# A change to a kernel

A Trainium2 kernel in raw Bass. Each change is traced through the code before it is run; then its result is given, and at the end why.

## The inputs

From the reference program:

~~~python
kernel_name = 'mk_adaln_d1_jaxref_r8_967b26'
~~~

The reference program's inputs, by name, type and shape:

~~~text
L0_attn_x: float32 [1, 2048, 128]
L0_attn_w_qkv: float32 [384, 128]
L0_attn_w_gated: float32 [128, 128]
L0_attn_w_proj: float32 [128, 128]
L0_attn_gn_weight: float32 [128]
L0_attn_gn_bias: float32 [128]
L0_ffn_weight_q: int8 [128, 128]
L0_ffn_weight_scale: float32 [128]
L0_ffn_bias: float32 [128]
L0_c: float32 [1, 128]
L0_wmod: float32 [128, 768]
~~~

## The kernel

This version passes the check below. Parts that the changes do not touch are left out, as marked.

~~~python
from contextlib import ExitStack
import numpy as np
import concourse.bass as bass
from concourse import mybir
F32 = mybir.dt.float32
BF16 = mybir.dt.bfloat16
I32 = mybir.dt.int32
ALU = mybir.AluOpType
ACT = mybir.ActivationFunctionType
AX = mybir.AxisListType
P = 128
T = 2048
C = 128
H, D = 16, 8
L = 32
NJ = P // L
NG = H // NJ
TILES = T // P
GT = 2
GROUPS = TILES // GT
GW = GT * P
NC = GW // L
EARLY = 4
BLOCKS = NJ + 1
LN_EPS = 1e-5
# ... lines 26 to 32 stand in the diff
    _n += _w
CONSTS = _n
def constants():
    gamma = 1.0 - 2.0 ** (-5.0 - np.arange(H))
    half = np.arange(0, D, 2, dtype=np.float32)
    freq = (np.float32(1.0) / np.float32(10000.0) ** (half / np.float32(D))).astype(np.float64)
    step = ((half + 0.4 * D) / (1.4 * D)).astype(np.float64) ** (1.0 / 512.0)
# ... lines 40 to 46 left out
    scale = D ** -0.5
    carry = np.zeros((H, 2, D // 2, H, 2, D // 2))
    for h in range(H):
        for i in range(D // 2):
            cos, sin, by = np.cos(P * freq[i]), np.sin(P * freq[i]), growth[h, i] ** P
            carry[h, 0, i, h, 0, i] = carry[h, 1, i, h, 1, i] = by * cos
            carry[h, 1, i, h, 0, i] = by * sin
            carry[h, 0, i, h, 1, i] = -by * sin
    head_of = p // D
    c = {
        "ident": np.eye(P),
        "ropec": np.concatenate([scale * table(cq, cq), table(ck, ck)], axis=1),
        "ropes": np.concatenate([scale * table(-sq, sq), table(-sk, sk)], axis=1),
        "carry": carry.reshape(P, P),
# ... lines 61 to 67 stand in the diff
    with ExitStack() as ctx:
        def sb(name, shape, dt=F32):
            return ctx.enter_context(nc.sbuf_tensor(name, shape, dt))
        def sem(name):
            return ctx.enter_context(nc.semaphore(name))
        X = sb("X", [P, TILES, C])
        K = sb("K", [P, CONSTS])
# ... lines 75 to 78 left out
        Gn = sb("Gn", [C, 2])
# ... lines 80 to 82 left out
        const = {k: K[:, a:b] for k, (a, b) in AT.items()}
        expo = sb("expo", [P, GT])
# ... lines 85 to 88 left out
        mrow = sb("mrow", [P, 4, C])
# ... lines 90 to 93 left out
        cb1 = sb("cb1", [P, C])
        WpG = sb("WpG", [C, C])
        gscale = sb("gscale", [P, C])
        gbias = sb("gbias", [P, C])
# ... lines 98 to 101 left out
        wpart = sb("wpart", [C, 3, C], BF16)
# ... lines 103 to 106 left out
        XN = sb("XN", [P, 2, GT, C])
        HT = sb("HT", [C, GROUPS, GW])
        SG = sb("SG", [C, T])
        T1 = sb("T1", [P, 2, 2 * C])
        T2 = sb("T2", [P, 2, 2 * C])
        QK = sb("QK", [P, 2, GT, 2 * C])
        VD = sb("VD", [P, 2, GT, NG, NJ, D])
        QT = sb("QT", [C, 2, GW])
        QG = sb("QG", [C, 2, NG, GW])
        KX = sb("KX", [C, 2, NC, NJ, L])
        VX = sb("VX", [P, 2, GT, NJ, NG, NJ, D])
        VB = sb("VB", [P, 2, NJ, GT, C])
        AM = sb("AM", [P, 3, NJ * P])
# ... lines 120 to 146 stand in the diff
        rx = sb("rx", [P, TILES])
# ... lines 148 to 154 stand in the diff
        pQ = [bank("pQ0"), bank("pQ1")]
        pR = bank("pR")
        pK = bank("pK")
        pA = [bank("pA0"), bank("pA1")]
# ... lines 159 to 167 stand in the diff
        mod_loaded = sem("mod_loaded")
        mod_rows_loaded = sem("mod_rows_loaded")
        weights_loaded = sem("weights_loaded")
        out_weights_loaded = sem("out_weights_loaded")
# ... lines 172 to 175 left out
        gates_ready = sem("gates_ready")
# ... lines 177 to 180 left out
        g_psum, g_ready = sem("g_psum"), sem("g_ready")
# ... lines 182 to 186 left out
        vx_low, vx_high = sem("vx_low"), sem("vx_high")
        qg_first = sem("qg_first")
        states_zeroed = sem("states_zeroed")
        kv_psum, states_ready = sem("kv_psum"), sem("states_ready")
# ... lines 191 to 207 stand in the diff
        block = ctx.enter_context(nc.Block())
        @block.sync
        def _(sp):
            def load_x(g):
                sp.dma_start(X[:, GT * g:GT * g + GT, :], x_tiles[:, GT * g:GT * g + GT, :]).then_inc(x_loaded[g], 16)
            load_x(0)
            sp.dma_start(Cc[:], cvec).then_inc(mod_loaded, 16)
            sp.dma_start(Wmod[:, 0:2 * C], wmod[:, 0:2 * C]).then_inc(mod_loaded, 16)
            sp.dma_start(K[:, 0:P], consts[:, 0:P]).then_inc(ident_loaded, 16)
            sp.dma_start(Wqkv[:], wqkv).then_inc(weights_loaded, 16)
            load_x(1)
            sp.dma_start(K[:, P:CONSTS], consts[:, P:CONSTS]).then_inc(consts_loaded, 16)
            sp.dma_start(Wg[:], wgate).then_inc(weights_loaded, 16)
            load_x(2)
            sp.dma_start(Wmod[:, 2 * C:6 * C], wmod[:, 2 * C:6 * C]).then_inc(mod_rows_loaded, 16)
            for g in range(3, GROUPS):
                load_x(g)
            sp.dma_start(Wp[:], wproj).then_inc(out_weights_loaded, 16)
            sp.dma_start(W8[:], wq8).then_inc(out_weights_loaded, 16)
            sp.dma_start(Gn[:, 0:1], gnw).then_inc(out_weights_loaded, 16)
            sp.dma_start(Gn[:, 1:2], gnb).then_inc(out_weights_loaded, 16)
            sp.dma_start(Frow[:, 0, :], wscale.partition_broadcast(P)).then_inc(out_weights_loaded, 16)
            sp.dma_start(Frow[:, 1, :], fbias.partition_broadcast(P)).then_inc(out_weights_loaded, 16)
            def prefix_v(g):
                b = g % 2
                sp.wait_ge(vd_ready, GT * (g + 1))
                if g >= 2:
                    sp.wait_ge(kv_psum, GT * (g - 1))
# ... lines 236 to 240 left out
            def spread_q(g):
                b = g % 2
                sp.wait_ge(qt_ready, g + 1)
                if g == 1:
                    sp.wait_ge(qg_zeroed, 1)
                if g >= 2:
                    sp.wait_ge(y_psum, g - 1)
                for q in range(NG):
                    rows = slice(L * q, L * q + L)
                    sp.dma_start(QG[rows, b, q, :], QT[rows, b, :]).then_inc(qg_loaded[b], 16)
            sp.wait_ge(vb_zeroed, 1)
            prefix_v(0)
            prefix_v(1)
            for g in range(1, GROUPS):
                spread_q(g)
                if g + 1 < GROUPS:
# ... lines 257 to 269 stand in the diff
            pool.memset(expo[:], -0.5)
            pool.memset(rbias[:, 0:1], ROUND)
            pool.memset(rbias[:, 1:2], -ROUND)
            pool.memset(VX[:], 0.0).then_inc(vx_zeroed, 1)
            def ln1_root(g):
                t = slice(GT * g, GT * g + GT)
                pool.wait_ge(ln1_mv, GT * (g + 1))
                pool.tensor_scalar(ve1[:, t], mv1[:, t, 1], LN_EPS, None, ALU.add).then_inc(ln1_ve, 1)
                pool.wait_ge(ln1_ve, g + 1)
                pool.tensor_tensor(rs1[:, t], ve1[:, t], expo[:], ALU.pow).then_inc(ln1_rstd, 1)
            def center(g):
                pool.wait_ge(ln1_rstd, g + 1)
                pool.wait_ge(ht_psum, g - 1)
                for i in range(GT):
                    n = GT * g + i
                    pool.tensor_scalar(XN[:, g % 2, i, :], X[:, n, :], mv1[:, n, 0:1], rs1[:, n:n + 1],
# ... lines 286 to 293 stand in the diff
                    pool.wait_ge(rope_parts, 2 * (n + 1))
                    if g >= 2:
                        pool.wait_ge(kv_psum, GT * (g - 1))
                    pool.tensor_tensor(QK[:, g % 2, i, :], T1[:, n % 2, :], T2[:, n % 2, :], ALU.add)\
                        .then_inc(qk_ready, 1)
            def gate_y(g):
                pool.wait_ge(y_ready, g + 1)
                pool.wait_ge(g_ready, g + 1)
                t = slice(GW * g, GW * g + GW)
                pool.tensor_tensor(SGY[:, t], Y[:, t], SG[:, t], ALU.mult).then_inc(gated_y, 1)
            def gated_weights():
                pool.wait_ge(gate_ready, 2)
                pool.tensor_tensor(gscale[:], Frow[:, 0, :], gate[:, 1, :], ALU.mult).then_inc(prep_step, 1)
                pool.tensor_tensor(WpG[:], Wp[:], gate[:, 0, :], ALU.mult).then_inc(prep_step, 1)
                pool.tensor_tensor(gbias[:], Frow[:, 1, :], gate[:, 1, :], ALU.mult).then_inc(gates_ready, 1)
                pool.wait_ge(prep_step, 1)
                pool.tensor_tensor(wf[:], wf0[:], gscale[:], ALU.mult).then_inc(prep_step, 1)
            def normed_weights():
                pool.wait_ge(prep_step, 2)
                pool.tensor_scalar(WpW[:], WpG[:], Gn[:, 0:1], None, ALU.mult).then_inc(gates_ready, 1)
                pool.tensor_scalar(WpB[:], WpG[:], Gn[:, 1:2], None, ALU.mult).then_inc(gates_ready, 1)
            def split_weights(k):
                part, rest, after = [(0, wf, wf1), (1, wf1, wf2), (2, wf2, None)][k]
                pool.wait_ge(prep_step, 3 + 2 * k)
                ins = pool.tensor_copy(wpart[:, part, :], rest[:])
                if after is None:
                    ins.then_inc(gates_ready, 1)
                else:
                    ins.then_inc(prep_step, 1)
                    pool.wait_ge(prep_step, 4 + 2 * k)
                    pool.tensor_tensor(after[:], rest[:], wpart[:, part, :], ALU.subtract).then_inc(prep_step, 1)
            pool.memset(QG[:, 0], 0.0)
# ... lines 326 to 331 stand in the diff
            add_rotations(1)
            ln1_root(3)
            for g in range(GROUPS):
                if g + 3 < GROUPS:
                    center(g + 3)
                if 1 <= g <= EARLY:
                    gate_y(g - 1)
# ... lines 339 to 344 left out
                if g == 4:
                    normed_weights()
                if g in (5, 6, 7):
# ... lines 348 to 359 stand in the diff
                if g >= 3:
                    pool.wait_ge(u_ready, GT * (g - 2))
# ... lines 362 to 379 stand in the diff
            act.activation(silu_c[:], Cc[:], ACT.Silu).then_inc(silu_ready, 1)
            def norm_in(g):
                act.wait_ge(mcol_ready, 2)
                act.wait_ge(ht_psum, g + 1)
                act.activation(HT[:, g, :], pH[:, 0:GW], ACT.Identity, bias=mcol[:, 0:1], scale=mcol[:, 1:2])\
                    .then_inc(ht_ready, 1)
            def gate_in(g):
                act.wait_ge(g_psum, g + 1)
                act.activation(SG[:, GW * g:GW * g + GW], pH[:, GW:2 * GW], ACT.Silu).then_inc(g_ready, 1)
            def late_gates_in(k):
                act.wait_ge(g_psum, EARLY + 2 * (k + 1))
                t = GW * (EARLY + 2 * k)
                act.activation(SG[:, t:t + 2 * GW], pQ[k][:], ACT.Silu).then_inc(g_ready, 2)
            def spread_k(g):
# ... lines 394 to 397 left out
                for j in range(NJ):
                    act.activation(KX[:, g % 2, :, j, :], pK[:, GW:2 * GW].rearrange("p (n t) -> p n t", t=L), ACT.Copy,
                                   scale=const["jmask"][:, j:j + 1])\
                        .then_inc(kx_ready, 1)
            def spread_v(g):
# ... lines 403 to 408 left out
                for m in range(NJ // 2, NJ):
                    for j in range(NJ):
                        act.copy(VX[L * j:L * j + L, b, :, m, :, j, :], VD[L * m:L * m + L, b, :, :, j, :])\
                            .then_inc(vx_high, 1)
            def keep_q(g):
                act.wait_ge(kt_psum, g + 1)
                if g == 2:
                    act.wait_ge(qg_first, NG)
                if g >= 3:
                    act.wait_ge(qg_loaded[g % 2], 16 * NG * ((g - 1) // 2))
# ... lines 419 to 424 stand in the diff
            keep_q(0)
            spread_k(0)
            spread_v(0)
            for g in range(GROUPS):
# ... lines 429 to 438 left out
                    norm_in(g + 3)
                if g < EARLY:
                    gate_in(g)
# ... lines 442 to 458 stand in the diff
                act.wait_ge(rx_ready, g + 1)
                if g >= 2:
                    act.wait_ge(u_psum, g - 1)
                for i in range(GT):
# ... lines 463 to 502 stand in the diff
        def _(dve):
            def ln1(g):
                dve.wait_ge(x_loaded[g], 16)
                for i in range(GT):
                    n = GT * g + i
                    dve.bn_stats(st1[:, n, :], X[:, n, :]).then_inc(ln1_stats, 1)
                for i in range(GT):
                    n = GT * g + i
                    dve.wait_ge(ln1_stats, n + 1)
                    dve.bn_aggr(mv1[:, n, :], st1[:, n, :]).then_inc(ln1_mv, 1)
            def ln1_apply(g):
                dve.wait_ge(ln1_rstd, g + 1)
                for i in range(GT):
                    n = GT * g + i
                    dve.tensor_scalar(XN[:, g % 2, i, :], X[:, n, :], mv1[:, n, 0:1], rs1[:, n:n + 1],
                                      ALU.subtract, ALU.mult).then_inc(xn_first, 1)
            def rope(g, i):
                dve.wait_ge(consts_loaded, 16)
                n = GT * g + i
                ps = pQ[n % 2]
# ... lines 523 to 525 left out
                dve.tensor_tensor(T1[:, n % 2, :], ps[:, 0:2 * C], const["ropec"], ALU.mult).then_inc(rope_parts, 1)
                by_half = lambda u: u.rearrange("p (h r i) -> p h r i", r=2, i=D // 2)
                dve.tensor_tensor(by_half(T2[:, n % 2, :]), by_half(ps[:, 0:2 * C])[:, :, ::-1, :],
                                  by_half(const["ropes"]), ALU.mult).then_inc(rope_parts, 1)
            def keep_v(g, i):
                b, n = g % 2, GT * g + i
                if i == 0 and g >= 2:
                    dve.wait_ge(vb_loaded[b], 16 * NJ * (g // 2))
                    dve.wait_ge(vx_high, NJ * NJ // 2 * (g - 1))
# ... lines 535 to 553 left out
            def states(n):
                dve.wait_ge(kv_psum, n + 1)
                if n >= 4:
                    dve.wait_ge(y_psum, n // GT - 1)
                dve.tensor_tensor(SC[:, n % 4], pR[:, 0:BLOCKS * L].rearrange("p (k e) -> p k e", e=L),
                                  const["kmask"][:, None, :].to_broadcast([C, BLOCKS, L]), ALU.mult)\
                    .then_inc(states_ready, 1)
            def mask_scores(n):
# ... lines 562 to 564 left out
                dve.tensor_tensor(AM[:, n % 3, :].rearrange("p (m t) -> p m t", t=L),
                                  pA[n % 2][:].rearrange("p (m t) -> p m t", t=L),
                                  const["mask"][:, None, :].to_broadcast([P, NJ * NG, L]), ALU.mult)\
# ... lines 568 to 574 stand in the diff
                    dve.wait_ge(mrow_ready, 1)
                    dve.scalar_tensor_tensor(gate_abs[:], raw, -1.0, raw, ALU.mult, ALU.max).then_inc(mod_step, 1)
                    dve.tensor_scalar(gate_sgn[:], raw, 0.0, 2.0, ALU.is_ge, ALU.mult).then_inc(mod_step, 1)
                elif k == 1:
                    dve.tensor_scalar(cb1[:], mrow[:, 2, :], 1.0, None, ALU.add)
                    dve.wait_ge(mod_step, 3)
                    dve.tensor_scalar(gate_big[:], gate_abs[:], 0.25, None, ALU.max).then_inc(mod_step, 1)
                else:
                    dve.wait_ge(mod_step, 4)
                    dve.scalar_tensor_tensor(gate[:], gate_sgn[:], -1.0, gate_big[:], ALU.add, ALU.mult)\
                        .then_inc(gate_ready, 1)
                    dve.wait_ge(out_weights_loaded, 16 * 6)
                    dve.tensor_copy(wf0[:], W8[:]).then_inc(gate_ready, 1)
# ... lines 588 to 593 left out
            dve.tensor_copy(mcol[:, 0:1], pA[0][:, 0:1]).then_inc(mcol_ready, 1)
            dve.tensor_scalar(mcol[:, 1:2], pA[0][:, 1:2], 1.0, None, ALU.add).then_inc(mcol_ready, 1)
# ... lines 596 to 599 left out
            dve.tensor_scalar(silu_b[:], silu_b[:], silu_c[:], None, ALU.mult).then_inc(silu_rows, 1)
# ... lines 601 to 611 left out
            for g in range(GROUPS):
# ... lines 613 to 617 left out
                if g == 0:
                    dve.wait_ge(mod_psum, 2)
                    dve.tensor_copy(mrow[:], pY[:].rearrange("p (a c) -> p a c", a=4)).then_inc(mrow_ready, 1)
                    spread_v(1)
                else:
                    group_stats(g - 1)
# ... lines 624 to 629 left out
                    states(0)
                states(GT * g + 1)
                if g + 4 < GROUPS:
# ... lines 633 to 692 stand in the diff
                t = slice(GT * g, GT * g + GT)
                dve.wait_ge(amax_ready, g + 1)
                dve.tensor_scalar(xs[:, t], am[:, t], Q_EPS, 1.0 / Q_MAX, ALU.max, ALU.mult).then_inc(xs_ready, 1)
            def inverse(g):
# ... lines 697 to 747 stand in the diff
            def keep_warm(n):
                for _ in range(n):
                    pe.matmul(pA[1][:, 0:P], warm[:], warm[:], start=True, stop=True)
# ... lines 751 to 754 left out
            pe.matmul(pA[0][:, 0:1], Wmod[:, 0:C], silu_c[:], start=True, stop=True)
            pe.matmul(pA[0][:, 1:2], Wmod[:, C:2 * C], silu_c[:], start=True, stop=True).then_inc(mod_psum, 1)
            def transpose_x(g):
# ... lines 758 to 764 left out
                if g >= 4:
                    pe.wait_ge(g_ready, min(g - 3, EARLY))
                for i in range(GT):
                    ins = pe.transpose(pH[:, P * i:P * i + P], XN[:, g % 2, i, :], ident)
                ins.then_inc(ht_psum, 1)
# ... lines 770 to 779 left out
            def project_gate(g):
                pe.wait_ge(ht_ready, min(g + 3, GROUPS))
                if g >= 1:
                    pe.wait_ge(g_ready, g)
                pe.matmul(pH[:, GW:2 * GW], Wg[:], HT[:, g, :], start=True, stop=True).then_inc(g_psum, 1)
            def late_gate(g):
                k, half = (g - EARLY) // 2, (g - EARLY) % 2
                pe.wait_ge(vd_ready, TILES)
                pe.matmul(pQ[k][:, GW * half:GW * half + GW], Wg[:], HT[:, g, :], start=True, stop=True)\
                    .then_inc(g_psum, 1)
            def transpose_qk(g):
                b = g % 2
                if g >= 1:
                    pe.wait_ge(qt_ready, g)
                    pe.wait_ge(kx_ready, NJ * g)
                for i in range(GT):
                    pe.wait_ge(qk_ready, GT * g + i + 1)
                    ins = pe.transpose(pK[:, P * i:P * i + P], QK[:, b, i, 0:C], ident)
                for i in range(GT):
                    ins = pe.transpose(pK[:, GW + P * i:GW + P * i + P], QK[:, b, i, C:2 * C], ident)
                ins.then_inc(kt_psum, 1)
            def chunk_states(g, i):
                b, n = g % 2, GT * g + i
                pe.wait_ge(vb_loaded[b], 16 * NJ * (g // 2 + 1))
# ... lines 804 to 811 left out
                for q in range(NG):
                    ch = slice(L * q, L * q + L)
                    ins = pe.matmul(pR[ch, 0:BLOCKS * L], const["carry"][:, ch],
                                    SC[:, (n - 1) % 4, NJ:BLOCKS, :].to_broadcast([C, BLOCKS, L]),
                                    start=False, stop=True, skip_group_check=True)
                ins.then_inc(kv_psum, 1)
            def scores(g, i):
# ... lines 819 to 821 left out
                for m in range(NJ):
                    t = slice(P * i + L * m, P * i + L * m + L)
                    ins = pe.matmul(pA[n % 2][:, P * m:P * m + P],
                                    KX[:, b, NJ * i + m, :, :].rearrange("p j s -> p (j s)"), QG[:, b, :, t],
                                    start=True, stop=True)
                ins.then_inc(a_psum, 1)
            def times_v(g, i):
                b, n = g % 2, GT * g + i
                pe.wait_ge(a_ready, n + 1)
                for m in range(NJ):
                    k = NJ * i + m
                    for q in range(NG):
                        ins = pe.matmul(pY[L * q:L * q + L, L * k:L * k + L],
# ... lines 835 to 837 left out
                ins.then_inc(y_partial, 1)
            def times_states(g, i):
# ... lines 840 to 842 left out
                for m in range(NJ):
                    k = NJ * i + m
                    for q in range(NG):
                        ins = pe.matmul(pY[L * q:L * q + L, L * k:L * k + L], SC[:, n % 4, m, :],
                                        QG[:, b, q, L * k:L * k + L], start=False, stop=True, skip_group_check=True)
                if i == GT - 1:
                    ins.then_inc(y_psum, 1)
# ... lines 850 to 856 left out
            pe.matmul(pY[:], silu_b[:], Wmod[:, 2 * C:6 * C], start=True, stop=True).then_inc(mod_psum, 1)
# ... lines 858 to 861 left out
            for g in range(GROUPS):
# ... lines 863 to 867 left out
                pe.wait_ge(kx_ready, NJ * (g + 1))
# ... lines 869 to 885 left out
                pe.wait_ge(vx_low, NJ * NJ // 2 * (g + 1))
                pe.wait_ge(vx_high, NJ * NJ // 2 * (g + 1))
# ... lines 888 to 898 left out
                if g + 1 < GROUPS:
                    chunk_states(g + 1, 0)
            def residual(g):
# ... lines 902 to 907 stand in the diff
                    pe.wait_ge(x2_ready, g - 3)
                pe.matmul(pP[b][:, 0:GW], ident, X[:, GT * g:GT * g + GT, :].rearrange("p i c -> p (i c)"),
# ... lines 910 to 916 stand in the diff
                    pe.matmul(dst, SG[:, t], WB[:], start=False, stop=False, skip_group_check=True)
                    ins = pe.matmul(dst, SGY[:, t], WA[:], start=False, stop=True, skip_group_check=True)
                ins.then_inc(proj_psum, 1)
            def transpose_u(g):
                b = g % 2
                pe.wait_ge(u_ready, GT * (g + 1))
                if g >= 2:
                    pe.wait_ge(xq_ready, g - 1)
# ... lines 925 to 978 stand in the diff
def kernel(**inputs):
    import concourse.bacc as bacc
    from concourse.bass_utils import run_bass_kernel_spmd as run
    a = {k: np.asarray(v) for k, v in inputs.items()}
    order = np.arange(C).reshape(H, D // 2, 2).transpose(0, 2, 1).reshape(C)
    rows = np.concatenate([order, C + order, 2 * C + np.arange(C)])
    arrays = {
        "x": a["L0_attn_x"].reshape(T, C),
        "wqkv": a["L0_attn_w_qkv"][rows].T,
        "wgate": a["L0_attn_w_gated"].T,
        "wproj": a["L0_attn_w_proj"].T,
# ... lines 990 to 1005 left out
~~~

## The check

Each version is built for the chip and then run in the instruction-level simulator with its race detector on. The run must end, and the outputs must be finite and agree with the reference within bounds. A version can fail by a data race, a semaphore race, a deadlock, NaN or inf, wrong values, a read of memory that it has not written, or a refusal by the build. The simulator fills memory that was never written with NaN and refuses most reads of bytes that still belong to an earlier tile. The race detector takes semaphore waits and drains, with what follows from them, as order. Queue order serves between TensorE's matmuls and transposes, except in the row-tile case below; on another engine it does not order a compute instruction's write after an earlier compute instruction's read, whatever the distance. It also counts as data races, when nothing orders them, two engines on one PSUM bank and 32-partition quadrant, reads included; two matmuls from different row tiles of one tiling mode into one bank and quadrant; and two Pool instructions in which different Q7 cores both read or both write the same 16 partitions, the cores being counted from each operand's start partition. A wait on an engine's compute instruction covers its earlier compute instructions. Most reads of SBUF or PSUM bytes last written under another tensor's name are refused, padding included.

## Change 1, to the kernel above

~~~diff
--- before.py
+++ after.py
@@ -26,7 +26,7 @@
 Q_EPS = 1e-6
 Q_MAX = 127.0
 ROUND = 12582912.0
-WIDTHS = dict(ident=P, ropec=2 * C, ropes=2 * C, carry=P, mask=L, kmask=L, jmask=NJ, heads=P)
+WIDTHS = dict(ident=P, ropec=2 * C, ropes=2 * C, carry=P, mask=L, kmask=L, jmask=NJ, heads=P, minus=P)
 AT, _n = {}, 0
 for _k, _w in WIDTHS.items():
     AT[_k] = (_n, _n + _w)
@@ -61,7 +61,8 @@
         "mask": np.arange(L)[None, :] >= (p % L)[:, None],
         "kmask": (head_of % NJ)[:, None] == (np.arange(L) // D)[None, :],
         "jmask": (head_of % NJ)[:, None] == np.arange(NJ)[None, :],
-        "heads": (head_of[:, None] == head_of[None, :]) / -float(D),
+        "heads": (head_of[:, None] == head_of[None, :]) / float(D),
+        "minus": (head_of[:, None] == head_of[None, :]) / -float(D),
     }
     return np.concatenate([np.asarray(c[k], np.float32) for k in WIDTHS], axis=1)
 def build(nc, x, wqkv, wgate, wproj, gnw, gnb, wq8, wscale, fbias, cvec, wmod, consts, out):
@@ -120,27 +121,26 @@
         SC = sb("SC", [C, 4, BLOCKS, L])
         Y = sb("Y", [C, T])
         SGY = sb("SGY", [C, T])
-        gst = sb("gst", [C, GROUPS, 6])
+        gst = sb("gst", [C, 6 * GROUPS + 3])
         gmv = sb("gmv", [C, 2])
-        ghead = sb("ghead", [C, 2])
+        ghead = sb("ghead", [C, 3])
         nmw = sb("nmw", [C, 1])
         WpW = sb("WpW", [C, C])
         WpB = sb("WpB", [C, C])
         WpN = sb("WpN", [C, C])
         WA = sb("WA", [C, C])
         WB = sb("WB", [C, C])
-        gsq = sb("gsq", [C, 1])
         gve = sb("gve", [C, 1])
         grs = sb("grs", [C, 1])
-        X2 = sb("X2", [P, 6, GT, C])
-        XB = sb("XB", [P, 6, GT, C])
-        st2 = sb("st2", [P, TILES, 6])
+        X2 = sb("X2", [P, GROUPS, GT, C])
+        XB = sb("XB", [P, GROUPS, GT, C])
+        st2 = sb("st2", [P, TILES, 9])
         mv2 = sb("mv2", [P, TILES, 2])
-        ve2 = sb("ve2", [P, TILES])
         rs2 = sb("rs2", [P, TILES])
         nb2 = sb("nb2", [P, TILES])
         Z = sb("Z", [P, 2, GT, C])
         ZC = sb("ZC", [P, 2, GT, C])
+        V1 = sb("V1", [P, 2, GT, C])
         H2 = sb("H2", [P, 3, GT, C])
         am = sb("am", [P, TILES])
         xs = sb("xs", [P, TILES])
@@ -148,7 +148,7 @@
         U = sb("U", [P, 2, GT, C])
         rbias = sb("rbias", [P, 2])
         XQ = sb("XQ", [C, 2, GW], BF16)
-        OUT = sb("OUT", [P, 4, GT, C])
+        OUT = sb("OUT", [P, GROUPS, GT, C])
         def bank(name):
             return ctx.enter_context(nc.psum_tensor(name, [P, 512], F32))
         pH = bank("pH")
@@ -159,9 +159,9 @@
         pY = bank("pY")
         pP = [pA[0], pA[1], pY, pH]
         pU = [pR, pK]
-        pF = [pQ[0], pQ[1]]
-        pT = [pA[0], pA[1]]
-        pL = [pY, pH]
+        pF = [pQ[0], pQ[1], pA[0], pA[1]]
+        pT = [pY, pH]
+        pL = [pA[1], pQ[0]]
         x_loaded = [sem(f"x_loaded{g}") for g in range(GROUPS)]
         consts_loaded = sem("consts_loaded")
         ident_loaded = sem("ident_loaded")
@@ -191,17 +191,19 @@
         a_psum, a_ready, y_partial = sem("a_psum"), sem("a_ready"), sem("y_partial")
         y_psum, y_ready, gn_stats = sem("y_psum"), sem("y_ready"), sem("gn_stats")
         gn_step, gn_psum, gn_ve, gn_rstd = sem("gn_step"), sem("gn_psum"), sem("gn_ve"), sem("gn_rstd")
-        gate_ready, prep_step, gated_y = sem("gate_ready"), sem("prep_step"), sem("gated_y")
+        gate_ready, prep_step = sem("gate_ready"), sem("prep_step")
+        gated_y, gated_late = sem("gated_y"), sem("gated_late")
+        eps_ready, v1_ready, h2_tile = sem("eps_ready"), sem("v1_ready"), sem("h2_tile")
         wa_ready, wb_ready = sem("wa_ready"), sem("wb_ready")
         proj_psum, x2_ready = sem("proj_psum"), sem("x2_ready")
         xb_ready = sem("xb_ready")
-        ln2_stats, ln2_mv, ln2_ve, ln2_rstd = sem("ln2_stats"), sem("ln2_mv"), sem("ln2_ve"), sem("ln2_rstd")
+        ln2_stats, ln2_mv, ln2_rstd = sem("ln2_stats"), sem("ln2_mv"), sem("ln2_rstd")
         nb2_ready = sem("nb2_ready")
         z_ready, zc_ready, h2_ready = sem("z_ready"), sem("zc_ready"), sem("h2_ready")
         amax_ready, xs_ready, rx_ready = sem("amax_ready"), sem("xs_ready"), sem("rx_ready")
         u_ready, u_psum, xq_ready = sem("u_ready"), sem("u_psum"), sem("xq_ready")
         ffn_psum, out_ready = sem("ffn_psum"), sem("out_ready")
-        out_stored = [sem(f"out_stored{b}") for b in range(4)]
+        out_stored = sem("out_stored")
         last_stored = sem("last_stored")
         x_tiles = x.rearrange("(n p) c -> p n c", p=P)
         out_tiles = out.rearrange("(n p) c -> p n c", p=P)
@@ -257,13 +259,12 @@
                     prefix_v(g + 1)
             for g in range(GROUPS - 1):
                 sp.wait_ge(out_ready, GT * (g + 1))
-                sp.dma_start(out_tiles[:, GT * g:GT * g + GT, :], OUT[:, g % 4, :, :]).then_inc(out_stored[g % 4], 16)
+                sp.dma_start(out_tiles[:, GT * g:GT * g + GT, :], OUT[:, g, :, :]).then_inc(out_stored, 16)
             for i in range(GT):
                 n = GT * (GROUPS - 1) + i
                 sp.wait_ge(out_ready, n + 1)
-                sp.dma_start(out_tiles[:, n, :], OUT[:, (GROUPS - 1) % 4, i, :]).then_inc(last_stored, 16)
-            for b in range(4):
-                sp.wait_ge(out_stored[b], 16 * ((GROUPS - 2 - b) // 4 + 1))
+                sp.dma_start(out_tiles[:, n, :], OUT[:, GROUPS - 1, i, :]).then_inc(last_stored, 16)
+            sp.wait_ge(out_stored, 16 * (GROUPS - 1))
             sp.wait_ge(last_stored, 16 * GT)
         @block.gpsimd
         def _(pool):
@@ -286,8 +287,8 @@
                                        ALU.subtract, ALU.mult).then_inc(xn_ready, 1)
             def ln2_root(g):
                 t = slice(GT * g, GT * g + GT)
-                pool.wait_ge(ln2_ve, g + 1)
-                pool.tensor_tensor(rs2[:, t], ve2[:, t], expo[:], ALU.pow).then_inc(ln2_rstd, 1)
+                pool.wait_ge(ln2_mv, GT * (g + 1))
+                pool.tensor_tensor(rs2[:, t], mv2[:, t, 1], expo[:], ALU.pow).then_inc(ln2_rstd, 1)
             def add_rotations(g):
                 for i in range(GT):
                     n = GT * g + i
@@ -326,6 +327,10 @@
             ln1_root(0)
             ln1_root(1)
             pool.memset(QG[:, 1], 0.0).then_inc(qg_zeroed, 1)
+            pool.memset(st2[:, :, 6:8], 0.0)
+            pool.memset(st2[:, :, 8:9], C * LN_EPS)
+            pool.memset(gst[:, 6 * GROUPS:6 * GROUPS + 2], 0.0)
+            pool.memset(gst[:, 6 * GROUPS + 2:6 * GROUPS + 3], T * LN_EPS).then_inc(eps_ready, 1)
             add_rotations(0)
             ln1_root(2)
             center(2)
@@ -348,12 +353,11 @@
                     split_weights(g - 5)
             pool.wait_ge(gn_ve, 1)
             pool.tensor_tensor(grs[:], gve[:], expo[:, 0:1], ALU.pow).then_inc(gn_rstd, 1)
-            for g in range(EARLY, GROUPS):
+            for g in range(EARLY + 2, GROUPS):
                 gate_y(g)
             def add_bias(g):
-                if g >= 6:
-                    pool.wait_ge(out_ready, GT * (g - 5))
-                pool.tensor_tensor(XB[:, g % 6], X2[:, g % 6], gbias[:, None, :].to_broadcast([P, GT, C]),
+                pool.wait_ge(x2_ready, g + 1)
+                pool.tensor_tensor(XB[:, g], X2[:, g], gbias[:, None, :].to_broadcast([P, GT, C]),
                                    ALU.add).then_inc(xb_ready, 1)
             def add_shift(g):
                 pool.wait_ge(zc_ready, g + 1)
@@ -362,18 +366,24 @@
                 pool.tensor_tensor(H2[:, g % 3], ZC[:, g % 2], mrow[:, 1:2, :].to_broadcast([P, GT, C]), ALU.add)\
                     .then_inc(h2_ready, 1)
             ln2_root(0)
+            add_bias(0)
             ln2_root(1)
             ln2_root(2)
-            for g in range(2, GROUPS - 1):
-                add_shift(g - 2)
-                add_bias(g - 2)
-                ln2_root(g + 1)
-            add_shift(GROUPS - 3)
-            add_shift(GROUPS - 2)
-            add_bias(GROUPS - 3)
-            add_shift(GROUPS - 1)
-            add_bias(GROUPS - 2)
-            add_bias(GROUPS - 1)
+            add_shift(0)
+            ln2_root(3)
+            add_bias(1)
+            add_shift(1)
+            add_shift(2)
+            ln2_root(4)
+            ln2_root(5)
+            add_shift(3)
+            add_bias(2)
+            ln2_root(6)
+            add_shift(4)
+            add_shift(5)
+            ln2_root(7)
+            for g in range(3, GROUPS):
+                add_bias(g)
         @block.scalar
         def _(act):
             act.wait_ge(mod_loaded, 32)
@@ -419,6 +429,8 @@
                 act.copy(QT[:, g % 2, :], pK[:, 0:GW]).then_inc(qt_ready, 1)
             def keep_y(g):
                 act.wait_ge(y_psum, g + 1)
+                if g == GROUPS - 1:
+                    act.wait_ge(gn_stats, GROUPS)
                 act.copy(Y[:, GW * g:GW * g + GW], pY[:, 0:GW]).then_inc(y_ready, 1)
             norm_in(0)
             norm_in(1)
@@ -442,17 +454,17 @@
             keep_y(GROUPS - 1)
             def keep_x2(g):
                 act.wait_ge(proj_psum, g + 1)
-                if g >= 6:
-                    act.wait_ge(xb_ready, g - 5)
-                    act.wait_ge(zc_ready, g - 5)
-                act.copy(X2[:, g % 6], pP[g % 4][:, 0:GW].rearrange("p (i c) -> p i c", i=GT)).then_inc(x2_ready, 1)
+                if g < 4:
+                    act.wait_ge(ln2_stats, GT * (g + 1))
+                act.copy(X2[:, g], pP[g % 4][:, 0:GW].rearrange("p (i c) -> p i c", i=GT)).then_inc(x2_ready, 1)
             def normed_x(g):
+                act.wait_ge(x2_ready, g + 1)
                 act.wait_ge(nb2_ready, g + 1)
                 if g >= 2:
                     act.wait_ge(zc_ready, g - 1)
                 for i in range(GT):
                     n = GT * g + i
-                    act.activation(Z[:, g % 2, i, :], X2[:, g % 6, i, :], ACT.Identity, bias=nb2[:, n:n + 1],
+                    act.activation(Z[:, g % 2, i, :], X2[:, g, i, :], ACT.Identity, bias=nb2[:, n:n + 1],
                                    scale=rs2[:, n:n + 1]).then_inc(z_ready, 1)
             def quantize(g):
                 b = g % 2
@@ -463,40 +475,51 @@
                     n = GT * g + i
                     act.activation(U[:, b, i, :], H2[:, g % 3, i, :], ACT.Identity, bias=rbias[:, 0:1],
                                    scale=rx[:, n:n + 1]).then_inc(u_ready, 1)
-            def unbias_tile(i):
-                act.wait_ge(u_psum, GROUPS - 1 + i + 1)
-                act.activation(XQ[:, (GROUPS - 1) % 2, P * i:P * i + P], pT[i][:, 0:P], ACT.Identity,
-                               bias=rbias[:, 1:2]).then_inc(xq_ready, 1)
             def unbias(g):
                 b = g % 2
                 act.wait_ge(u_psum, g + 1)
                 if g >= 2:
                     act.wait_ge(ffn_psum, g - 1)
                 act.activation(XQ[:, b, :], pU[b][:, 0:GW], ACT.Identity, bias=rbias[:, 1:2]).then_inc(xq_ready, 1)
+            def unbias_tile(i):
+                act.wait_ge(u_psum, GROUPS - 1 + i + 1)
+                act.wait_ge(ffn_psum, GROUPS - 2)
+                act.activation(XQ[:, (GROUPS - 1) % 2, P * i:P * i + P], pT[i][:, 0:P], ACT.Identity,
+                               bias=rbias[:, 1:2]).then_inc(xq_ready, 1)
             late_gates_in(0)
             act.wait_ge(gates_ready, 2)
             act.wait_ge(gn_rstd, 1)
             act.activation(WA[:], WpW[:], ACT.Copy, scale=grs[:]).then_inc(wa_ready, 1)
             late_gates_in(1)
-            for g in range(3):
-                keep_x2(g)
-            for g in range(1, GROUPS - 1):
-                if g >= 3:
-                    quantize(g - 3)
-                normed_x(g - 1)
-                if g + 2 < GROUPS:
-                    keep_x2(g + 2)
-                if g >= 3:
-                    unbias(g - 3)
-            normed_x(GROUPS - 2)
-            quantize(GROUPS - 4)
-            normed_x(GROUPS - 1)
-            unbias(GROUPS - 4)
-            quantize(GROUPS - 3)
-            quantize(GROUPS - 2)
-            unbias(GROUPS - 3)
-            quantize(GROUPS - 1)
-            unbias(GROUPS - 2)
+            keep_x2(0)
+            keep_x2(1)
+            normed_x(0)
+            keep_x2(2)
+            keep_x2(3)
+            keep_x2(4)
+            normed_x(1)
+            normed_x(2)
+            keep_x2(5)
+            normed_x(3)
+            quantize(0)
+            keep_x2(6)
+            keep_x2(7)
+            quantize(1)
+            normed_x(4)
+            normed_x(5)
+            quantize(2)
+            unbias(0)
+            unbias(1)
+            quantize(3)
+            unbias(2)
+            quantize(4)
+            unbias(3)
+            quantize(5)
+            unbias(4)
+            quantize(6)
+            quantize(7)
+            unbias(5)
+            unbias(6)
             for i in range(GT):
                 unbias_tile(i)
         @block.vector
@@ -568,7 +591,7 @@
                     .then_inc(a_ready, 1)
             def group_stats(g):
                 dve.wait_ge(y_ready, g + 1)
-                dve.bn_stats(gst[:, g, :], Y[:, GW * g:GW * g + GW]).then_inc(gn_stats, 1)
+                dve.bn_stats(gst[:, 6 * g:6 * g + 6], Y[:, GW * g:GW * g + GW]).then_inc(gn_stats, 1)
             def gates(k):
                 raw = mrow[:, ::3, :]
                 if k == 0:
@@ -633,60 +656,78 @@
                     ln1(g + 4)
                 if g < 3:
                     gates(g)
-            group_stats(GROUPS - 1)
+            dve.wait_ge(y_psum, GROUPS)
+            dve.bn_stats(gst[:, 6 * (GROUPS - 1):6 * GROUPS], pY[:, 0:GW]).then_inc(gn_stats, 1)
+            dve.wait_ge(eps_ready, 1)
             dve.wait_ge(gn_stats, GROUPS)
-            dve.bn_aggr(gmv[:], gst[:].rearrange("p g s -> p (g s)")).then_inc(gn_step, 1)
+            dve.bn_aggr(gmv[:], gst[:]).then_inc(gn_step, 1)
             dve.wait_ge(gn_step, 1)
             dve.scalar_tensor_tensor(gmv[:, 1:2], gmv[:, 0:1], gmv[:, 0:1], gmv[:, 1:2], ALU.mult, ALU.add)\
                 .then_inc(gn_step, 1)
             dve.wait_ge(gn_psum, 1)
-            dve.tensor_copy(ghead[:], pR[:, 0:2]).then_inc(gn_step, 1)
+            dve.tensor_copy(ghead[:], pR[:, 0:3]).then_inc(gn_step, 1)
+            dve.tensor_tensor(nmw[:], pR[:, 2:3], Gn[:, 0:1], ALU.mult).then_inc(gn_step, 1)
             dve.wait_ge(gn_step, 3)
-            dve.tensor_scalar(gsq[:], ghead[:, 0:1], ghead[:, 0:1], LN_EPS, ALU.mult, ALU.subtract)\
-                .then_inc(gn_step, 1)
-            dve.tensor_tensor(nmw[:], ghead[:, 0:1], Gn[:, 0:1], ALU.mult).then_inc(gn_step, 1)
+            dve.scalar_tensor_tensor(gve[:], ghead[:, 0:1], ghead[:, 2:3], ghead[:, 1:2], ALU.mult, ALU.add)\
+                .then_inc(gn_ve, 1)
             dve.wait_ge(gn_step, 4)
-            dve.scalar_tensor_tensor(gve[:], ghead[:, 1:2], -1.0, gsq[:], ALU.mult, ALU.subtract).then_inc(gn_ve, 1)
-            dve.wait_ge(gn_step, 5)
             dve.wait_ge(gates_ready, 3)
             dve.tensor_scalar(WpN[:], WpG[:], nmw[:], None, ALU.mult).then_inc(gn_step, 1)
-            dve.wait_ge(gn_step, 6)
+            dve.wait_ge(gn_step, 5)
             dve.wait_ge(gn_rstd, 1)
             dve.scalar_tensor_tensor(WB[:], WpN[:], grs[:], WpB[:], ALU.mult, ALU.add).then_inc(wb_ready, 1)
+            def gate_y(g):
+                dve.wait_ge(g_ready, EARLY + 2)
+                t = slice(GW * g, GW * g + GW)
+                dve.tensor_tensor(SGY[:, t], Y[:, t], SG[:, t], ALU.mult).then_inc(gated_late, 1)
+            for g in range(EARLY, EARLY + 2):
+                gate_y(g)
+            def stats2(g):
+                if g < 4:
+                    dve.wait_ge(proj_psum, g + 1)
+                else:
+                    dve.wait_ge(x2_ready, g + 1)
+                for i in range(GT):
+                    x2 = pP[g][:, P * i:P * i + P] if g < 4 else X2[:, g, i, :]
+                    dve.bn_stats(st2[:, GT * g + i, 0:6], x2).then_inc(ln2_stats, 1)
+            def moments2(g):
+                for i in range(GT):
+                    n = GT * g + i
+                    dve.wait_ge(ln2_stats, n + 1)
+                    dve.bn_aggr(mv2[:, n, :], st2[:, n, :]).then_inc(ln2_mv, 1)
+            def ln2(g):
+                stats2(g)
+                moments2(g)
             def shift(g):
                 t = slice(GT * g, GT * g + GT)
                 dve.wait_ge(ln2_rstd, g + 1)
                 dve.scalar_tensor_tensor(nb2[:, t], mv2[:, t, 0], -1.0, rs2[:, t], ALU.mult, ALU.mult)\
                     .then_inc(nb2_ready, 1)
-            def ln2(g):
-                dve.wait_ge(x2_ready, g + 1)
-                for i in range(GT):
-                    dve.bn_stats(st2[:, GT * g + i, :], X2[:, g % 6, i, :]).then_inc(ln2_stats, 1)
-                for i in range(GT):
-                    n = GT * g + i
-                    dve.wait_ge(ln2_stats, n + 1)
-                    dve.bn_aggr(mv2[:, n, :], st2[:, n, :]).then_inc(ln2_mv, 1)
-            def variance(g):
-                t = slice(GT * g, GT * g + GT)
-                dve.wait_ge(ln2_mv, GT * (g + 1))
-                dve.tensor_scalar(ve2[:, t], mv2[:, t, 1], LN_EPS, None, ALU.add).then_inc(ln2_ve, 1)
             def modulate(g):
                 dve.wait_ge(z_ready, GT * (g + 1))
                 if g >= 2:
                     dve.wait_ge(h2_ready, g - 1)
                 dve.tensor_tensor(ZC[:, g % 2], Z[:, g % 2], cb1[:, None, :].to_broadcast([P, GT, C]), ALU.mult)\
                     .then_inc(zc_ready, 1)
-            def finish(g, i):
-                b, n = g % 2, GT * g + i
-                dve.wait_ge(ffn_psum, g + 1)
-                dve.wait_ge(xb_ready, g + 1)
-                if g >= 4:
-                    dve.wait_ge(out_stored[g % 4], 16)
-                dve.scalar_tensor_tensor(OUT[:, g % 4, i, :], pF[b][:, P * i:P * i + P], xs[:, n:n + 1],
-                                         XB[:, g % 6, i, :], ALU.mult, ALU.add).then_inc(out_ready, 1)
+            def center(g, i):
+                n = GT * g + i
+                dve.wait_ge(x2_ready, g + 1)
+                dve.wait_ge(ln2_mv, n + 1)
+                dve.scalar_tensor_tensor(V1[:, g % 2, i, :], X2[:, g, i, :], mv2[:, n, 0:1], cb1[:],
+                                         ALU.subtract, ALU.mult).then_inc(v1_ready, 1)
+            def affine(g, i):
+                n = GT * g + i
+                dve.wait_ge(ln2_rstd, g + 1)
+                dve.wait_ge(v1_ready, n - GT * (GROUPS - 2) + 1)
+                dve.wait_ge(u_ready, GT * (g - 2))
+                dve.scalar_tensor_tensor(H2[:, g % 3, i, :], V1[:, g % 2, i, :], rs2[:, n:n + 1], mrow[:, 1, :],
+                                         ALU.mult, ALU.add).then_inc(h2_tile, 1)
             def absmax(g):
                 t = slice(GT * g, GT * g + GT)
-                dve.wait_ge(h2_ready, g + 1)
+                if g < GROUPS - 2:
+                    dve.wait_ge(h2_ready, g + 1)
+                else:
+                    dve.wait_ge(h2_tile, GT * (g - GROUPS + 3))
                 dve.tensor_reduce(am[:, t], H2[:, g % 3], AX.X, ALU.max, apply_absolute_value=True)\
                     .then_inc(amax_ready, 1)
             def scale(g):
@@ -697,51 +738,73 @@
                 t = slice(GT * g, GT * g + GT)
                 dve.wait_ge(xs_ready, g + 1)
                 dve.reciprocal(rx[:, t], xs[:, t]).then_inc(rx_ready, 1)
-            last = GROUPS - 1
-            for g in range(2):
-                ln2(g)
-                variance(g)
-            for g in range(1, last):
-                shift(g - 1)
-                ln2(g + 1)
-                variance(g + 1)
-                if g == last - 1:
-                    shift(g)
-                if g >= 2:
-                    absmax(g - 2)
-                    if g >= 4:
-                        finish(g - 4, 0)
-                    scale(g - 2)
-                    if g >= 4:
-                        finish(g - 4, 1)
-                    inverse(g - 2)
-                modulate(g - 1)
-            shift(last)
-            modulate(last - 1)
-            absmax(last - 2)
-            finish(last - 4, 0)
-            scale(last - 2)
-            finish(last - 4, 1)
-            inverse(last - 2)
-            absmax(last - 1)
-            modulate(last)
-            scale(last - 1)
-            inverse(last - 1)
-            absmax(last)
-            scale(last)
-            inverse(last)
-            finish(last - 3, 0)
-            finish(last - 3, 1)
-            for g in range(last - 2, last):
+            def finish(g, i):
+                n = GT * g + i
+                dve.wait_ge(ffn_psum, g + 1 if g < GROUPS - 1 else GROUPS + i)
+                dve.wait_ge(xb_ready, g + 1)
+                ps = pF[g % 4][:, P * i:P * i + P] if g < GROUPS - 1 else pL[i][:, 0:P]
+                dve.scalar_tensor_tensor(OUT[:, g, i, :], ps, xs[:, n:n + 1], XB[:, g, i, :], ALU.mult, ALU.add)\
+                    .then_inc(out_ready, 1)
+            ln2(0)
+            ln2(1)
+            shift(0)
+            ln2(2)
+            stats2(3)
+            modulate(0)
+            shift(1)
+            moments2(3)
+            shift(2)
+            ln2(4)
+            absmax(0)
+            modulate(1)
+            scale(0)
+            shift(3)
+            inverse(0)
+            modulate(2)
+            ln2(5)
+            absmax(1)
+            modulate(3)
+            scale(1)
+            absmax(2)
+            inverse(1)
+            shift(4)
+            ln2(6)
+            scale(2)
+            shift(5)
+            inverse(2)
+            ln2(7)
+            modulate(4)
+            absmax(3)
+            modulate(5)
+            scale(3)
+            center(6, 0)
+            inverse(3)
+            center(6, 1)
+            center(7, 0)
+            absmax(4)
+            center(7, 1)
+            scale(4)
+            absmax(5)
+            inverse(4)
+            affine(6, 0)
+            affine(6, 1)
+            scale(5)
+            affine(7, 0)
+            inverse(5)
+            affine(7, 1)
+            absmax(6)
+            finish(0, 0)
+            finish(0, 1)
+            absmax(7)
+            scale(6)
+            finish(1, 0)
+            inverse(6)
+            scale(7)
+            finish(1, 1)
+            inverse(7)
+            for g in range(2, GROUPS):
                 for i in range(GT):
                     finish(g, i)
-            for i in range(GT):
-                n = GT * last + i
-                dve.wait_ge(ffn_psum, last + i + 1)
-                dve.wait_ge(xb_ready, GROUPS)
-                dve.wait_ge(out_stored[last % 4], 16)
-                dve.scalar_tensor_tensor(OUT[:, last % 4, i, :], pL[i][:, 0:P], xs[:, n:n + 1],
-                                         XB[:, last % 6, i, :], ALU.mult, ALU.add).then_inc(out_ready, 1)
         @block.tensor
         def _(pe):
             ident = const["ident"]
@@ -902,6 +965,7 @@
                 b = g % 4
                 if g == 2:
                     pe.wait_ge(y_ready, GROUPS)
+                    pe.wait_ge(gn_stats, GROUPS)
                 if g == 3:
                     pe.wait_ge(ht_ready, GROUPS)
                 if g >= 4:
@@ -910,7 +974,12 @@
                           start=True, stop=False, skip_group_check=True)
             def project_out(g):
                 b = g % 4
-                pe.wait_ge(gated_y, g + 1)
+                if g < EARLY:
+                    pe.wait_ge(gated_y, g + 1)
+                elif g < EARLY + 2:
+                    pe.wait_ge(gated_late, g - EARLY + 1)
+                else:
+                    pe.wait_ge(gated_y, g - 1)
                 for i in range(GT):
                     t = slice(GW * g + P * i, GW * g + P * i + P)
                     dst = pP[b][:, P * i:P * i + P]
@@ -925,54 +994,52 @@
                 for i in range(GT):
                     ins = pe.transpose(pU[b][:, P * i:P * i + P], U[:, b, i, :], ident)
                 ins.then_inc(u_psum, 1)
+            def transpose_tile(i):
+                pe.wait_ge(u_ready, GT * (GROUPS - 1) + i + 1)
+                pe.wait_ge(x2_ready, GROUPS - 1 + i)
+                pe.transpose(pT[i][:, 0:P], U[:, (GROUPS - 1) % 2, i, :], ident).then_inc(u_psum, 1)
             def feed_forward(g):
-                b = g % 2
                 pe.wait_ge(xq_ready, g + 1)
-                if g >= 2:
-                    pe.wait_ge(out_ready, GT * (g - 1))
+                if g >= 4:
+                    pe.wait_ge(out_ready, GT * (g - 3))
                 for i in range(GT):
                     for w in range(3):
-                        ins = pe.matmul(pF[b][:, P * i:P * i + P], XQ[:, b, P * i:P * i + P], wpart[:, w, :],
+                        ins = pe.matmul(pF[g % 4][:, P * i:P * i + P], XQ[:, g % 2, P * i:P * i + P], wpart[:, w, :],
                                         start=(w == 0), stop=(w == 2))
                 ins.then_inc(ffn_psum, 1)
-            residual(3)
-            late_gate(EARLY)
-            late_gate(EARLY + 1)
-            residual(0)
-            pe.wait_ge(gn_step, 2)
-            pe.matmul(pR[:, 0:2], const["heads"], gmv[:], start=True, stop=True).then_inc(gn_psum, 1)
-            late_gate(EARLY + 2)
-            late_gate(EARLY + 3)
-            residual(1)
-            residual(2)
-            pe.wait_ge(wb_ready, 1)
-            pe.wait_ge(wa_ready, 1)
-            for g in range(GROUPS):
-                if g >= 4:
-                    residual(g)
-                project_out(g)
-                if g == GROUPS - 2:
-                    transpose_u(0)
-            pe.wait_ge(gates_ready, 4)
-            for g in range(GROUPS - 3):
-                if g >= 1:
-                    transpose_u(g)
-                feed_forward(g)
-            transpose_u(GROUPS - 3)
-            transpose_u(GROUPS - 2)
-            feed_forward(GROUPS - 3)
-            def transpose_tile(i):
-                pe.wait_ge(u_ready, GT * (GROUPS - 1) + i + 1)
-                pe.wait_ge(x2_ready, GROUPS)
-                pe.transpose(pT[i][:, 0:P], U[:, (GROUPS - 1) % 2, i, :], ident).then_inc(u_psum, 1)
             def feed_forward_tile(i):
                 pe.wait_ge(xq_ready, GROUPS - 1 + i + 1)
+                pe.wait_ge(out_ready, GT * (4 + i))
                 for w in range(3):
                     ins = pe.matmul(pL[i][:, 0:P], XQ[:, (GROUPS - 1) % 2, P * i:P * i + P], wpart[:, w, :],
                                     start=(w == 0), stop=(w == 2))
                 ins.then_inc(ffn_psum, 1)
+            residual(3)
+            residual(0)
+            late_gate(EARLY)
+            pe.wait_ge(gn_step, 2)
+            pe.matmul(pR[:, 0:2], const["heads"], gmv[:], start=True, stop=True)
+            pe.matmul(pR[:, 2:3], const["minus"], gmv[:, 0:1], start=True, stop=True).then_inc(gn_psum, 1)
+            for g in range(EARLY + 1, GROUPS):
+                late_gate(g)
+            residual(1)
+            pe.wait_ge(wb_ready, 1)
+            pe.wait_ge(wa_ready, 1)
+            for g in range(GROUPS):
+                if g == 2 or g >= 4:
+                    residual(g)
+                project_out(g)
+            pe.wait_ge(gates_ready, 4)
+            transpose_u(0)
+            transpose_u(1)
+            feed_forward(0)
+            for g in range(2, GROUPS - 2):
+                transpose_u(g)
+                feed_forward(g - 1)
+            transpose_u(GROUPS - 2)
             transpose_tile(0)
             transpose_tile(1)
+            feed_forward(GROUPS - 3)
             feed_forward(GROUPS - 2)
             for i in range(GT):
                 feed_forward_tile(i)
~~~

### Trace

1. The diff, hunk by hunk.
- `WIDTHS` and `constants`: a new `minus` block. `heads` turns positive.
- Buffers: `gst` flat [C, 51], `ghead` 3 wide, `st2` 9 wide. `gsq` and `ve2` go. `X2`, `XB` and `OUT` have one slot per group. `V1` is new.
- Banks: `pF` = pQ0, pQ1, pA0, pA1. `pT` = pY, pH. `pL` = pA1, pQ0.
- Semaphores: `gated_late`, `eps_ready`, `v1_ready`, `h2_tile` come. `ln2_ve` goes. `out_stored` becomes one.
- SP: stores from `OUT[:, g]`. Pool: four memsets, `ln2_root` on `mv2`, the late `gate_y` loop only for 6 and 7, `add_bias` and `add_shift` reordered.
- ACT: `keep_y`, `keep_x2`, tail order. DVE: last group statistics from pY, group-norm algebra, `gate_y` 4 and 5, `stats2`, `center`, `affine`, tail. PE: two small matmuls and a new tail order.

2. Space. Growth is 512 B (K), 2048 each for X2 and XB, 4096 for OUT, 2048 for V1 and about 200 for the rest, near 11 KiB. The printed tiles come to roughly 140 KiB before the weights, so no limit is near.

3. Epsilon through the statistics. `gst` holds 16 triples from eight `bn_stats` plus (0, 0, T*LN_EPS). The total count is 8*256 = 2048 = T, so the aggregated variance gains exactly LN_EPS. `st2` holds two triples plus (0, 0, C*LN_EPS), count 128 = C, with the same effect. This rests on the triple being count, mean, count times variance. The Trainium skill does not say so, nor what a zero count does; a weighted formula yields finite values. The pads are written by Pool, the last with `eps_ready`. DVE waits `eps_ready` 1 before the first `bn_aggr` of `gst`, and the `st2` reads come later still. `bn_stats` writes only columns 0:6 of `st2` and 0:48 of `gst`, disjoint from the pads.

4. Group norm algebra. `gmv[:,1]` becomes var+eps+mean². `heads` averages mean and that sum, and `minus` gives the negated average mean in `pR[:, 2:3]`. `gve` = m*(-m) + E2 + eps, the right variance. `nmw` = -m*Gn, as before. The second `start=True` in pR clears bits, not data, over the bank, and the first matmul was already complete as a sum. `gn_step`: aggr 1, square 2, copy 3, nmw 4, WpN 5; the waits 2, 3, 4, 5 match. `nmw` has one PSUM input. `Gn` is covered by the earlier wait of 16*6.

5. Can DVE and ACT collide on pY? DVE waits `y_psum` 8 and reads it. `keep_y(7)` waits `gn_stats` 8 first. `residual(2)` waits `y_ready` 8 and `gn_stats` 8. That closes pY.

6. `gate_y(4)` and `(5)` on DVE: SG comes from `late_gates_in(0)`, giving `g_ready` 6, which is the wait. Y groups 4 and 5: `group_stats(6)` waited `y_ready` 7. PE: group 4 waits `gated_late` 1, group 5 waits 2, group 6 waits `gated_y` 5, group 7 waits 6. Pool gives 4 early and then 5 and 6. The counts match.

7. Start of the tail, for a cycle. ACT `late_gates_in(0)` needs `g_psum` 6. PE reaches `late_gate(5)` after `gn_step` 2, which needs only `y_psum`, `gn_stats` and `eps_ready`. Then `gn_psum`, `gn_ve`, `gn_rstd`, WA and WB follow. No cycle. Early `residual(0)` writes pA0, whose last reads are covered by PE's `a_ready` wait in `times_v`.

8. `pP` banks. For g<4, `stats2(g)` waits `proj_psum` g+1 and reads PSUM; `keep_x2(g)` waits `ln2_stats` 2(g+1). `residual(4)` waits `x2_ready` 1, `residual(7)` waits 4. So DVE, ACT and PE take each bank in turn. For g>=4 DVE reads X2 after `x2_ready` g+1.

9. Middle of the tail. ACT `normed_x(0)` needs `shift(0)`, which follows `ln2(1)` (`proj_psum` 2) and `ln2_root(0)`. DVE `stats2(3)` precedes `modulate(0)`, and PE reaches `project_out(3)` without x2. DVE `ln2(4)` needs `x2_ready` 5; ACT gets there with `nb2_ready` 1 only. `absmax(1)` needs `add_shift(1)`, after `ln2_root(3)` (`ln2_mv` 8), already done. `ln2(6)` needs `keep_x2(6)`, behind `quantize(0)`, whose `inverse(0)` is earlier on DVE. `modulate(4)` needs `normed_x(4)`, behind `quantize(1)`, with `inverse(1)` earlier. All advance.

10. Later DVE. `absmax(5)` needs `add_shift(5)`: `u_ready` 6, `quantize(2)`, `u_psum` 1 from `transpose_u(0)`. `affine(6)` waits `u_ready` 8: `quantize(3)` needs `inverse(3)` (earlier) and, through `unbias(1)`, `transpose_u(1)`. `affine(7)` waits 10: `quantize(4)` needs `inverse(4)` (earlier) and `unbias(2)`, so `ffn_psum` 1 and `transpose_u(2)`; both are reachable. `finish(1,0)` precedes `inverse(6)` and needs `ffn_psum` 2, which PE issues after `transpose_u(2)` with no need of group 6.

11. Does `affine` overwrite a live H2? Group 6 takes slot 0, last held by group 3: ACT is covered by `u_ready` 8, and DVE's own `absmax(3)` by the `amax_ready` wait in `scale(3)`. Group 7 takes slot 1, covered by `u_ready` 10 and `scale(4)`. V1 slots 0 and 1 are written once. `v1_ready` waits run 1 to 4. `h2_tile` waits are 2 and 4. Z and ZC keep their `zc_ready` and `h2_ready` guards. `cb1` and `mv2` are covered by `mod_step` and `ln2_mv`.

12. Feed-forward banks. Group 0 on pQ0: `wa_ready` covers `late_gates_in(0)`. Group 1 on pQ1: `xq_ready` follows `late_gates_in(1)`. Groups 2 and 3 on pA0 and pA1: ACT did `keep_x2(4)` and `(5)` before its unbias. Groups 4, 5, 6 wait `out_ready` 2, 4, 6. Tile 0 on pA1 waits 8 (group 3 finished). Tile 1 on pQ0 waits 10 (group 4 finished). `finish(7,i)` waits `ffn_psum` 8 and 9, matching seven groups plus tiles.

13. `transpose_tile`: pY needs `x2_ready` 7, pH needs 8; both waited. `unbias_tile` writes XQ slot 1 after `ffn_psum` 6, so `feed_forward(5)` has read it. PE issues both tile transposes before `feed_forward(5)`; they need `u_ready` 15 and 16, and ACT's `quantize(7)` needs `u_psum` 6 and `inverse(7)`, which needs only `ffn_psum` 2. `unbias(6)` needs `ffn_psum` 5, and `feed_forward(4)` precedes `transpose_u(6)`. Its own `out_ready` 2 is `finish(0)`. No cycle.

14. Pool and SP. `add_bias(g)` waits `x2_ready` g+1; `gbias` is covered by Pool's later `prep_step` waits. `out_stored` is awaited only at the full 112, and each OUT slot is written once, so no wait can pass on a partial count.

15. Weighing. Ordering and counts close everywhere traced. The riskiest new access is `affine` writing H2, closed by `dve.wait_ge(u_ready, GT * (g - 2))` together with `scale`'s wait. The remaining doubt is the 9- and 51-wide `bn_aggr` with a zero-count triple. The forecast is a pass.

Verdict before the run: it passes the check (chance of passing: 87 in 100).

### Result

The version passed the check. It also gave the right result on a Trainium2 chip.

## Why change 1 passed

A near version was refused by the build:

~~~text
AssertionError: tensor_tensor: in0 and in1 cannot both be in PSUM; an instruction reads at most one non-scalar input from PSUM (copy one to SBUF first)
  line 1029, in kernel: build(nc, *args, out)
  line 506, in build: @block.vector
  line 649, in _: dve.tensor_tensor(gsq[:], pR[:, 0:1], pR[:, 2:3], ALU.mult).then_inc(gn_step, 1)
~~~

From that version to this one (the hunks that bear on the fault; 11 others are left out):

~~~diff
--- before.py
+++ after.py
@@ -124,4 +124,5 @@
         gst = sb("gst", [C, 6 * GROUPS + 3])
         gmv = sb("gmv", [C, 2])
+        ghead = sb("ghead", [C, 3])
         nmw = sb("nmw", [C, 1])
         WpW = sb("WpW", [C, C])
@@ -130,5 +131,4 @@
         WA = sb("WA", [C, C])
         WB = sb("WB", [C, C])
-        gsq = sb("gsq", [C, 1])
         gve = sb("gve", [C, 1])
         grs = sb("grs", [C, 1])
@@ -647,8 +666,9 @@
                 .then_inc(gn_step, 1)
             dve.wait_ge(gn_psum, 1)
-            dve.tensor_tensor(gsq[:], pR[:, 0:1], pR[:, 2:3], ALU.mult).then_inc(gn_step, 1)
+            dve.tensor_copy(ghead[:], pR[:, 0:3]).then_inc(gn_step, 1)
             dve.tensor_tensor(nmw[:], pR[:, 2:3], Gn[:, 0:1], ALU.mult).then_inc(gn_step, 1)
             dve.wait_ge(gn_step, 3)
-            dve.tensor_tensor(gve[:], pR[:, 1:2], gsq[:], ALU.add).then_inc(gn_ve, 1)
+            dve.scalar_tensor_tensor(gve[:], ghead[:, 0:1], ghead[:, 2:3], ghead[:, 1:2], ALU.mult, ALU.add)\
+                .then_inc(gn_ve, 1)
             dve.wait_ge(gn_step, 4)
             dve.wait_ge(gates_ready, 3)
~~~

The change forms the group-norm variance from three averages that the matmuls leave in bank pR. The easy slip is to multiply two of those columns straight from PSUM. The near version did so with `dve.tensor_tensor(gsq[:], pR[:, 0:1], pR[:, 2:3], ALU.mult)`, and the build refused it: an instruction reads at most one non-scalar input from PSUM.

The rule stands in the message. The Trainium skill's PSUM page agrees, saying that trn2 reads the second such input as zeros and reports no error. That form on a chip is not run.

Here `dve.tensor_copy(ghead[:], pR[:, 0:3])` moves the three columns to SBUF. After `dve.wait_ge(gn_step, 3)`, `scalar_tensor_tensor` reads only `ghead`. The `nmw` product has one PSUM input, `pR[:, 2:3]`, beside `Gn` in SBUF. The algebra holds: the mean times its negation, plus the second moment that already carries epsilon.

The other shared accesses are ordered too. On pY, `keep_y` waits `gn_stats`. On the first four projection groups, `keep_x2` waits `ln2_stats`. `affine` waits `u_ready` before it reuses an H2 slot.

The trace in hindsight. The forecast was right. Step 4 decided it: it followed the variance algebra, counted the copy as `gn_step` 3 and noted that "`nmw` has one PSUM input". It did not spell out that the new `gve` instruction, which now forms the product that the near version's `gsq` line took from two PSUM columns, has none. Steps 5 and 8 closed the bank sharing, and steps 9 to 13 the waits of the new tail.

The recounted values agree: `gn_step` 1 to 5, `out_stored` 112, `ffn_psum` 8 and 9 for the last tiles, `u_ready` 8 and 10 for `affine`.

Step 3 rested on a guess about the statistics triple and a zero count. The result settles that the 9-wide and 51-wide aggregations give values within the check's bounds, in the simulator and on the chip.

To carry over. When a change makes vector arithmetic read matmul results directly from PSUM, count the non-scalar PSUM inputs of each instruction (pointer scalars do not count); at most one is allowed, and copying the others to SBUF first, with that copy awaited, is the cure used here.
